# A change to a kernel

A Trainium2 kernel in raw Bass. Each change is traced through the code before it is run; then its result is given, and at the end why.

## The inputs

From the reference program:

~~~python
kernel_name = 'mk_xattn_seq_d1_seqx_r4_473709'
_drawn_inputs = setup_inputs
def setup_inputs(seed: int=0):
    np.random.seed(seed)
    _w = jnp.asarray
    def _rec_inputs():
        import jax
        import jax.numpy as jnp
        _rk = jax.random.key(seed)
        x = -0.000125 + 0.9999 * jax.random.normal(jax.random.fold_in(_rk, 1), (2, 512, 512), jnp.float32)
        _lenS = 512 - jax.random.randint(jax.random.fold_in(_rk, 7), (2,), 0, max(1, 512 // 4) + 1, jnp.int32)
        _lenS2 = 1024 - jax.random.randint(jax.random.fold_in(_rk, 8), (2,), 0, max(1, 1024 // 4) + 1, jnp.int32)
        _ctx_1024P = jax.random.normal(jax.random.fold_in(_rk, 11), (2, 16, 256), jnp.float32)
        _ctx_1024c = jax.random.dirichlet(jax.random.fold_in(_rk, 511), 0.3 * jnp.ones((16,), jnp.float32), (2, 1024))
        _ctx_1024t = jnp.einsum('bsk,bkd->bsd', _ctx_1024c, _ctx_1024P)
        _ctx_1024t = _ctx_1024t * jax.lax.rsqrt(jnp.mean(jnp.square(_ctx_1024t)) + 1e-12) * 0.953939
        ctx_1024 = 4.13588e-05 + 0.999923 * (_ctx_1024t + 0.3 * jax.random.normal(jax.random.fold_in(_rk, 611), (2, 1024, 256), jnp.float32))
        return (x, ctx_1024)
    x, ctx_1024 = _rec_inputs()
    def _L0_xattn_setup():
        import jax, jax.numpy as jnp
        import numpy as np
        EPS = 1e-06
        def _rmsnorm(x, w):
            var = jnp.mean(jnp.square(x), axis=-1, keepdims=True)
            return x * jax.lax.rsqrt(var + EPS) * w
        key = jax.random.key(seed)
        ks = jax.random.split(key, 6)
        B, N, M = (4, 1024, 512)
        d_model, memory_dim = (512, 256)
        hidden_states = jax.random.normal(ks[0], (B, N, d_model), dtype=jnp.float32)
        memory = jax.random.normal(ks[1], (B, M, memory_dim), dtype=jnp.float32)
        W_mem = jax.random.normal(ks[2], (d_model, memory_dim), dtype=jnp.float32) / np.sqrt(memory_dim)
        W_gate = jax.random.normal(ks[3], (d_model, 2 * d_model), dtype=jnp.float32) / np.sqrt(2 * d_model)
        b_gate = jax.random.normal(ks[4], (d_model,), dtype=jnp.float32) * 0.01
        norm_w = jnp.ones((d_model,), dtype=jnp.float32)
        return {'hidden_states': hidden_states, 'memory': memory, 'W_mem': W_mem, 'W_gate': W_gate, 'b_gate': b_gate, 'norm_w': norm_w}
    _L0_xattn_all = _L0_xattn_setup()
    _L0_xattn_in = {k: v for k, v in _L0_xattn_all.items() if k in ('W_mem', 'W_gate', 'b_gate', 'norm_w')}
    del _L0_xattn_all
    return {'x': x, 'ctx_1024': ctx_1024, 'L0_xattn_W_mem': _L0_xattn_in['W_mem'], 'L0_xattn_W_gate': _L0_xattn_in['W_gate'], 'L0_xattn_b_gate': _L0_xattn_in['b_gate'], 'L0_xattn_norm_w': _L0_xattn_in['norm_w']}
def setup_inputs(seed=0):
    import zlib
    import numpy as np
    out = dict(_drawn_inputs(seed))
    spreads = {'L0_xattn_norm_w': (1.0, 0.2)}
    factors = {'L0_xattn_b_gate': 53.777}
    for name, (base, spread) in spreads.items():
        noise = np.random.default_rng([zlib.crc32(name.encode()), seed]).standard_normal(out[name].shape)
        drawn = base * np.exp(spread * noise) if base else spread * noise
        out[name] = jnp.asarray(drawn.astype(out[name].dtype))
    for name, factor in factors.items():
        out[name] = (out[name] * factor).astype(out[name].dtype)
    return out
~~~

## The kernel

This version passes the check below. Parts that the changes do not touch are left out, as marked.

~~~python
import concourse.bass as bass
from concourse import mybir
from contextlib import ExitStack
def xattn_kernel(nc, xT, ctxT, ctxN, w_mem, w_memT, w_gateT, x_rows, b_gate, norm_w, out):
    f32 = mybir.dt.float32
# ... lines 6 to 12 stand in the diff
    KM = M // P
    D, E = KD * P, KE * P
    T = N // P
# ... lines 16 to 23 stand in the diff
        def sb(name, shape, dt=f32):
            return ctx.enter_context(nc.sbuf_tensor(name, shape, dt))
        def pair(name, shape):
            return sb(name + "_hi", shape, f32r), sb(name + "_lo", shape, f32r)
        def sem(name):
            return ctx.enter_context(nc.semaphore(name))
        xT_s = pair("xT", [P, B, KD, N])
        ctxT_s = pair("ctxT", [P, KE, M])
        ctxN_s = pair("ctxN", [P, KM, E])
        wm_s = pair("wm", [P, KE, KD, P])
# ... lines 34 to 45 stand in the diff
        gain = sb("gain", [P, D])
        xr = sb("xr", [P, 2, D])
# ... lines 48 to 63 stand in the diff
            hi, lo = (o[(slice(None), *place)] for o in operand)
            index_of[key] = len(blocks)
            blocks.append((src, hi, lo, key))
        def wm_block(c, half):
            ks = slice(half * KD // 2, (half + 1) * KD // 2)
# ... lines 69 to 71 left out
        def ctxT_block(b, c, h):
            cols = slice(h * BANK, (h + 1) * BANK)
            block(("ctxT", b, c, h), ctxT[b, :, c, cols], ctxT_s, c, cols)
        def ctxN_block(b, j):
            rows = slice(2 * j, 2 * j + 2)
            block(("ctxN", b, j), ctxN[b, :, rows], ctxN_s, rows)
# ... lines 78 to 96 left out
        for c in range(KE):
            for h in range(2):
                ctxT_block(1, c, h)
        for k in range(KD):
            wgT_block(k)
        for c in range(KE):
            block(("wmT", c), w_memT[:, c], wmT_s, c)
        for j in range(KM // 2):
            ctxN_block(1, j)
        NB = len(blocks)
        LAST = B * T - 1
        HALVES = (slice(0, D // 2), slice(D // 2, D))
        def slot(i):
            hi = blocks[i][1]
            if len(hi.shape) == 2:
# ... lines 112 to 118 stand in the diff
        vec_loaded = sem("vec_loaded")
# ... lines 120 to 126 stand in the diff
        hi_done = sem("hi_done")
        lo_dve = sem("lo_dve")
# ... lines 129 to 144 stand in the diff
        half_done = sem("half_done")
        gx_done = sem("gx_done")
        arg_done = sem("arg_done")
# ... lines 148 to 154 stand in the diff
        rstd_done = sem("rstd_done")
        res_done = sem("res_done")
# ... lines 157 to 169 stand in the diff
            else:
# ... lines 171 to 177 stand in the diff
        @block_ctx.sync
        def _(sp):
            def load_x(j):
                sp.dma_start(xr[:, j % 2], x_rows[j]).then_inc(x_loaded[j % 2], 16)
            for i, (src, _, _, key) in enumerate(blocks):
                if i >= RING:
                    sp.wait_ge(hi_done, i - RING + 1)
                    wait_lo(sp, i - RING)
                sp.dma_start(slot(i), src).then_inc(loaded[i], 16)
                if key == ("xT", 1, KD - 1):
                    sp.dma_start(bias[:], b_gate.partition_broadcast(P)).then_inc(vec_loaded, 16)
                    sp.dma_start(gain[:], norm_w.partition_broadcast(P)).then_inc(vec_loaded, 16)
                if key == ("wgT", 0):
                    load_x(0)
                    load_x(1)
            for j in range(LAST):
                sp.wait_ge(res_done, j + 1)
                sp.dma_start(out[j], res[:, j % 2]).then_inc(stored[j % 2], 16)
                if j + 2 < B * T:
                    load_x(j + 2)
            sp.wait_ge(last_res, 1)
            sp.dma_start(out[LAST], res[:, LAST % 2]).then_inc(stored[LAST % 2], 16)
            for done in stored:
# ... lines 201 to 216 stand in the diff
                    pool.wait_ge(vec_loaded, 32)
                if j >= 2:
                    pool.wait_ge(stored[j % 2], 16 * (j // 2))
                nc.gpsimd.tensor_tensor(res[:, j % 2], gate[:, j % 2], gain[:], ALU.mult)\
                    .then_inc(gained, 1)
            def norm_factor(j):
                pool.wait_ge(mean_done, j + 1 + (j == LAST))
# ... lines 224 to 233 stand in the diff
        @block_ctx.scalar
        def _(act):
            act.wait_ge(one_set, 1)
            nc.scalar.activation(one[:], one[:], ACT.Exp).then_inc(act_ready, 1)
            def split_hi(*ids):
                for i in ids:
                    _, hi, _, key = blocks[i]
                    act.wait_ge(loaded[i], 16)
                    wait_place(act, key)
                    nc.scalar.activation(hi, slot(i), ACT.Copy).then_inc(hi_done, 1)
# ... lines 244 to 270 stand in the diff
                    act.wait_ge(mc_sum, nth_tile(b - 1, T - 1))
                nc.scalar.activation(aT_s[0][:, c], acc[:, c], ACT.Copy).then_inc(a_hi, 1)
            def gate_tanh(j):
                act.wait_ge(arg_done, j + 1)
                nc.scalar.activation(gate[:, j % 2], gate[:, j % 2], ACT.Tanh, scale=0.5)\
                    .then_inc(tanh_done, 1)
            def normalize(j):
                act.wait_ge(gained, j + 1)
                act.wait_ge(rstd_done, j + 1)
                nc.scalar.activation(res[:, j % 2], res[:, j % 2], ACT.Copy,
                                     scale=rstd[:, j:j + 1]).then_inc(res_done, 1)
            split_hi(0, 1, 2, 3, 4, 5, 6, 7, 8, 9)
# ... lines 283 to 326 stand in the diff
                gate_tanh(j)
                normalize(j)
            for h, cols in enumerate(HALVES):
                act.wait_ge(arg_done, LAST + h + 1)
                nc.scalar.activation(gate[:, LAST % 2, cols], gate[:, LAST % 2, cols], ACT.Tanh, scale=0.5)\
                    .then_inc(tanh_done, 1)
        @block_ctx.vector
        def _(dve):
            nc.vector.memset(warm[:].bitcast(mybir.dt.uint32), 0).then_inc(warm_set, 1)
            nc.vector.memset(one[:], 1.0).then_inc(one_set, 1)
            def split_lo(*ids):
                for i in ids:
                    _, hi, lo, key = blocks[i]
                    dve.wait_ge(hi_done, i + 1)
                    wait_place(dve, key)
                    nc.vector.tensor_tensor(lo, slot(i), hi.bitcast(f32), ALU.subtract).then_inc(lo_dve, 1)
            def query_lo(b, c):
                dve.wait_ge(q_hi, nth_chunk(b, c))
# ... lines 345 to 364 stand in the diff
                nc.vector.tensor_tensor(aT_s[1][:, c], acc[:, c], aT_s[0][:, c].bitcast(f32),
# ... lines 366 to 373 stand in the diff
            def gate_x(b, t):
                j = T * b + t
# ... lines 376 to 382 stand in the diff
                dve.wait_ge(gx_done, j + 1)
                dve.wait_ge(ga_sum, j + 1)
# ... lines 385 to 391 stand in the diff
                j = T * b + t
# ... lines 393 to 399 stand in the diff
                dve.wait_ge(gated, j + 1)
                dve.wait_ge(x_loaded[j % 2], 16 * (j // 2 + 1))
                nc.vector.scalar_tensor_tensor(out=gate[:, j % 2], in0=gate[:, j % 2],
                                               scalar=half_inv[:, j:j + 1], in1=xr[:, j % 2],
                                               op0=ALU.mult, op1=ALU.add).then_inc(fused, 1)
            def mean_square(j):
                dve.wait_ge(fused, j + 1)
                nc.vector.tensor_tensor_reduce(gx[:, j % 2], gate[:, j % 2], gate[:, j % 2], 1.0 / D, EPS,
                                               ALU.mult, ALU.add, mean_sq[:, j:j + 1]).then_inc(mean_done, 1)
            def finish(b, t):
                gated_context(b, t)
                fuse(b, t)
                mean_square(T * b + t)
# ... lines 413 to 445 stand in the diff
                dve.wait_ge(rstd_done, LAST + 1)
                nc.vector.tensor_scalar(res[:, n], res[:, n], rstd[:, LAST:], None, ALU.mult)\
                    .then_inc(last_res, 1)
            split_lo(0, 1, 2, 3, 4, 5, 6, 7, 8, 9)
# ... lines 450 to 495 stand in the diff
            finish_last()
        @block_ctx.tensor
        def _(pe):
            HI, LO = 0, 1
# ... lines 500 to 506 stand in the diff
                    for stationary, moving, wait in terms:
                        if (left, right) == (HI, HI) and wait is not None:
                            wait(HI)
                        if (left, right) == (HI, LO) and wait is not None:
                            wait(LO)
                        last = nc.tensor.matmul(psum, stationary(left), moving(right), start=(n == 0),
                                                stop=(n == 3 * len(terms) - 1))
                        n += 1
                last.then_inc(done, 1)
            def input_wait(key):
                def wait(half):
                    if half == HI:
                        pe.wait_ge(hi_done, index_of[key] + 1)
                    else:
                        wait_lo(pe, index_of[key])
                return wait
            def queries(b, c, ks):
                if b and ks[0] == 0:
                    pe.wait_ge(q_lo, nth_chunk(b - 1, c))
                for k in ks:
                    wm_i, xT_i = index_of["wm", c, 2 * k // KD], index_of["xT", b, k]
                    for left, right in ((HI, HI), (LO, HI), (HI, LO)):
                        if (left, right) == (HI, HI):
                            pe.wait_ge(hi_done, max(wm_i, xT_i) + 1)
                        elif left == LO:
# ... lines 532 to 534 left out
                        last = nc.tensor.matmul(acc[:, c], wm_s[left][:, c, k], xT_s[right][:, b, k],
                                                start=(k == 0 and (left, right) == (HI, HI)),
# ... lines 537 to 667 stand in the diff
    import concourse.bacc as bacc
    from concourse.bass_utils import run_bass_kernel_spmd
    P = 128
    x, mem, wm, wg = (np.asarray(a) for a in (x, ctx_1024, L0_xattn_W_mem, L0_xattn_W_gate))
    B, N, D = x.shape
    M, E = mem.shape[1:]
    KD, KE, KM = D // P, E // P, M // P
    arrays = {
        "xT": x.reshape(B, N, KD, P).transpose(0, 3, 2, 1),
        "ctxT": mem.reshape(B, M, KE, P).transpose(0, 3, 2, 1),
        "ctxN": mem.reshape(B, KM, P, E).transpose(0, 2, 1, 3),
        "w_mem": wm.reshape(KD, P, KE, P).transpose(1, 2, 0, 3),
        "w_memT": wm.reshape(D, KE, P).transpose(2, 1, 0),
        "w_gateT": wg.reshape(D, 2 * KD, P).transpose(2, 1, 0),
        "x_rows": x.reshape(B * N // P, P, D),
# ... lines 683 to 693 left out
~~~

## The check

Each version is built for the chip and then run in the instruction-level simulator with its race detector on. The run must end, and the outputs must be finite and agree with the reference within bounds. A version can fail by a data race, a semaphore race, a deadlock, NaN or inf, wrong values, a read of memory that it has not written, or a refusal by the build. The simulator fills memory that was never written with NaN and refuses most reads of bytes that still belong to an earlier tile. The race detector takes semaphore waits and drains, with what follows from them, as order. Queue order serves between TensorE's matmuls and transposes, except in the row-tile case below; on another engine it does not order a compute instruction's write after an earlier compute instruction's read, whatever the distance. It also counts as data races, when nothing orders them, two engines on one PSUM bank and 32-partition quadrant, reads included; two matmuls from different row tiles of one tiling mode into one bank and quadrant; and two Pool instructions in which different Q7 cores both read or both write the same 16 partitions, the cores being counted from each operand's start partition. A wait on an engine's compute instruction covers its earlier compute instructions. Most reads of SBUF or PSUM bytes last written under another tensor's name are refused, padding included.

## Change 1, to the kernel above

~~~diff
--- before.py
+++ after.py
@@ -6,7 +6,7 @@
     f32r = mybir.dt.float32r
     ALU = mybir.AluOpType
     ACT = mybir.ActivationFunctionType
-    AX = mybir.AxisListType
+    MAX_OF = bass.bass_isa.ReduceOp.max
     P = 128
     B, _, KD, N = xT.shape
     KE, M = ctxT.shape[2:]
@@ -16,8 +16,9 @@
     BANK = 512
     SCALE = float(D) ** -0.5
     EPS = 1e-6
-    RING = 8
+    RING = 7
     WARM = 35
+    BANKS = 6
     assert N == BANK and D == BANK and M == 2 * BANK and KE == 2 and T == 4
     ctx = ExitStack()
     with ctx:
@@ -34,12 +35,13 @@
         wmT_s = pair("wmT", [P, KE, D])
         wgT_s = pair("wgT", [P, 2 * KD, D])
         qT_s = pair("qT", [P, KE, N])
-        aT_s = pair("aT", [P, KE, N])
+        aT_s = [w[:, KD:KD + KE] for w in wgT_s]
         pT_s = pair("pT", [P, KM, N])
         wcT_s = [w[:].rearrange("p c k n -> p c (k n)") for w in wm_s]
         ring = sb("ring", [P, RING, BANK])
-        probs = sb("probs", [P, 2, M])
-        ident = sb("ident", [P, P])
+        scores_sb = sb("scores_sb", [P, KM, N])
+        top = sb("top", [P, N])
+        shift = sb("shift", [P, N])
         warm = sb("warm", [P, P], mybir.dt.bfloat16)
         one = sb("one", [P, 1])
         bias = sb("bias", [P, D])
@@ -48,16 +50,13 @@
         gx = sb("gx", [P, 2, D])
         gate = sb("gate", [P, 2, D])
         res = sb("res", [P, 2, D])
-        neg_max = sb("neg_max", [P, B * T])
-        row_sum = sb("row_sum", [P, B * T])
         inv_sum = sb("inv_sum", [P, B * T])
         half_inv = sb("half_inv", [P, B * T])
         mean_sq = sb("mean_sq", [P, B * T + 1])
         rstd = sb("rstd", [P, B * T])
         neg_half = sb("neg_half", [P, 1])
-        wide = ctx.enter_context(nc.psum_tensor("wide", [P, 4, BANK], f32))
+        wide = ctx.enter_context(nc.psum_tensor("wide", [P, BANKS, BANK], f32))
         acc = ctx.enter_context(nc.psum_tensor("acc", [P, 2, BANK], f32))
-        turn = ctx.enter_context(nc.psum_tensor("turn", [P, 2, BANK], f32))
         blocks = []
         index_of = {}
         def block(key, src, operand, *place):
@@ -112,7 +111,7 @@
                 return ring[:, i % RING, 0:hi.shape[1]]
             a, c = hi.shape[1:]
             return ring[:, i % RING, 0:a * c].rearrange("p (a c) -> p a c", a=a)
-        ON_DVE = set(range(0, 12)) | {25, 27}
+        ON_DVE = set(range(0, 12)) | set(range(20, 28))
         dve_lo = [i for i in range(NB) if i in ON_DVE]
         pool_lo = [i for i in range(NB) if i not in ON_DVE]
         loaded = [sem(f"loaded{i}") for i in range(NB)]
@@ -120,7 +119,6 @@
         x_loaded = [sem(f"x_loaded{i}") for i in range(2)]
         stored = [sem(f"stored{i}") for i in range(2)]
         warm_set = sem("warm_set")
-        ident_set = sem("ident_set")
         one_set = sem("one_set")
         neg_half_set = sem("neg_half_set")
         act_ready = sem("act_ready")
@@ -129,16 +127,21 @@
         lo_pool = sem("lo_pool")
         q_sum = sem("q_sum")
         scores_sum = sem("scores_sum")
-        turned = sem("turned")
         wc_sum = sem("wc_sum")
         a_sum = sem("a_sum")
         gx_sum = sem("gx_sum")
         ga_sum = sem("ga_sum")
         mc_sum = sem("mc_sum")
         q_hi, q_lo = sem("q_hi"), sem("q_lo")
-        max_done = sem("max_done")
-        probs_done = sem("probs_done")
-        pT_hi, pT_lo = sem("pT_hi"), sem("pT_lo")
+        copied = sem("copied")
+        maxed = sem("maxed")
+        shift_set = sem("shift_set")
+        shifted = sem("shifted")
+        exped = sem("exped")
+        pT_hi = sem("pT_hi")
+        pT_lo = sem("pT_lo")
+        summed = sem("summed")
+        sum_sum = sem("sum_sum")
         wc_hi, wc_lo = sem("wc_hi"), sem("wc_lo")
         a_hi, a_lo = sem("a_hi"), sem("a_lo")
         inv_done = sem("inv_done")
@@ -148,7 +151,7 @@
         tanh_done = sem("tanh_done")
         gated = sem("gated")
         fused = sem("fused")
-        mc_half = sem("mc_half")
+        ga_half, mc_half = sem("ga_half"), sem("mc_half")
         gated_half, fused_half = sem("gated_half"), sem("fused_half")
         gained, last_gained = sem("gained"), sem("last_gained")
         mean_done = sem("mean_done")
@@ -157,13 +160,32 @@
         last_res = sem("last_res")
         def nth_tile(b, t):
             return T * b + t + 1
-        def nth_turn(b, t, h):
-            return 2 * (T * b + t) + h + 1
+        def nth_score(b, k):
+            return KM * b + k + 1
+        def nth_join(b, k):
+            return (KM - 1) * b + k
         def nth_chunk(b, c):
             return KE * b + c + 1
-        def bank_of(b, t, use):
-            return (3 * (T * b + t) + use) % 4
-        last_banks = (bank_of(B - 1, T - 1, 2), bank_of(B, 0, 0))
+        uses = [("scores", 0, k) for k in range(KM)] + [("wc", c) for c in range(KE)] + [("sum", 0)]
+        uses += [("scores", 1, k) for k in range(KM)]
+        for j in range(LAST):
+            uses += [("gx", j)] + [("sum", 1)] * (j == T) + [("ga", j), ("mc", j)]
+        uses += [("gx", LAST)] + [(use, LAST, h) for use in ("ga", "mc") for h in range(2)]
+        def bank(*use):
+            return uses.index(use) % BANKS
+        def wait_bank(eng, *use):
+            n = uses.index(use) - BANKS
+            if n < 0:
+                return
+            kind, i = uses[n][0:2]
+            if kind == "scores":
+                k = uses[n][2]
+                eng.wait_ge(copied, nth_score(i, k))
+                if k:
+                    eng.wait_ge(maxed, nth_join(i, k))
+            else:
+                eng.wait_ge({"wc": wc_lo, "sum": inv_done, "gx": gx_done, "ga": arg_done, "mc": gated}[kind],
+                            i + 1)
         def wait_lo(eng, i):
             if i in ON_DVE:
                 eng.wait_ge(lo_dve, dve_lo.index(i) + 1)
@@ -171,7 +193,7 @@
                 eng.wait_ge(lo_pool, pool_lo.index(i) + 1)
         def wait_place(eng, key):
             if key[0:2] == ("ctxT", 1):
-                eng.wait_ge(scores_sum, nth_tile(0, T - 1))
+                eng.wait_ge(scores_sum, nth_score(0, KM - 1))
             if key[0:2] == ("ctxN", 1):
                 eng.wait_ge(a_sum, nth_chunk(0, KE - 1))
         block_ctx = ctx.enter_context(nc.Block())
@@ -201,16 +223,24 @@
                 sp.wait_ge(done, 16 * B * T // 2)
         @block_ctx.gpsimd
         def _(pool):
-            nc.gpsimd.memset(ident[:], 0.0).then_inc(ident_set, 1)
             nc.gpsimd.memset(neg_half[:], -0.5).then_inc(neg_half_set, 1)
-            pool.wait_ge(ident_set, 1)
-            nc.gpsimd.affine_select(out=ident[:], in_=ident[:], compare_op=ALU.not_equal, fill=1.0,
-                                    base=0, pattern=[[-1, P]], channel_multiplier=1).then_inc(ident_set, 1)
             def split_lo(i):
                 _, hi, lo, key = blocks[i]
                 pool.wait_ge(hi_done, i + 1)
                 wait_place(pool, key)
                 nc.gpsimd.tensor_tensor(lo, slot(i), hi.bitcast(f32), ALU.subtract).then_inc(lo_pool, 1)
+            def maximum(b):
+                pool.wait_ge(maxed, nth_join(b, KM - 1))
+                if b:
+                    pool.wait_ge(shifted, nth_score(b - 1, KM - 1))
+                nc.gpsimd.partition_all_reduce(shift[:], top[:], P, MAX_OF).then_inc(shift_set, 1)
+                pool.wait_ge(shift_set, b + 1)
+            def add_probs(b, k):
+                pool.wait_ge(exped, nth_score(b, k))
+                if k >= 2:
+                    pool.wait_ge(summed, nth_join(b, k - 1))
+                nc.gpsimd.tensor_tensor(top[:], scores_sb[:, 0] if k == 1 else top[:], scores_sb[:, k],
+                                        ALU.add).then_inc(summed, 1)
             def gain_rows(j):
                 pool.wait_ge(fused, j + 1)
                 if j == 0:
@@ -224,10 +254,27 @@
                 col = slice(j, j + 1)
                 nc.gpsimd.tensor_tensor(rstd[:, col], mean_sq[:, j + (j == LAST):j + (j == LAST) + 1],
                                         neg_half[:], ALU.pow).then_inc(rstd_done, 1)
-            for i in pool_lo:
+            for i in range(12, 20):
                 split_lo(i)
+            maximum(0)
+            add_probs(0, 1)
+            split_lo(28)
+            add_probs(0, 2)
+            add_probs(0, 3)
+            split_lo(29)
+            for k in range(4, KM):
+                add_probs(0, k)
+            for i in range(30, NB):
+                split_lo(i)
+            maximum(1)
             pool.wait_ge(neg_half_set, 1)
-            for j in range(LAST):
+            add_probs(1, 1)
+            for j in range(T):
+                gain_rows(j)
+                norm_factor(j)
+                for k in range(2 * j + 2, min(2 * j + 4, KM)):
+                    add_probs(1, k)
+            for j in range(T, LAST):
                 gain_rows(j)
                 norm_factor(j)
             norm_factor(LAST)
@@ -244,27 +291,25 @@
             def query_hi(b, c):
                 act.wait_ge(q_sum, nth_chunk(b, c))
                 if b:
-                    act.wait_ge(scores_sum, nth_tile(b - 1, T - 1))
+                    act.wait_ge(scores_sum, nth_score(b - 1, KM - 1))
                 nc.scalar.activation(qT_s[0][:, c], acc[:, c], ACT.Copy, scale=SCALE).then_inc(q_hi, 1)
-            def softmax(b, t):
-                j = T * b + t
-                act.wait_ge(max_done, nth_tile(b, t))
-                if j >= 2:
-                    act.wait_ge(turned, 2 * (j - 1))
-                nc.scalar.activation(probs[:, j % 2], wide[:, 2 * (t % 2):2 * (t % 2) + 2], ACT.Exp,
-                                     bias=neg_max[:, j:j + 1], accum_out=row_sum[:, j:j + 1])\
-                    .then_inc(probs_done, 1)
-            def turned_hi(b, t):
-                for h in range(2):
-                    act.wait_ge(turned, nth_turn(b, t, h))
-                    if b and t == 0 and h == 0:
-                        act.wait_ge(a_sum, nth_chunk(b - 1, KE - 1))
-                    nc.scalar.activation(pT_s[0][:, 4 * h:4 * h + 4, t * P:(t + 1) * P],
-                                         turn[:, h].rearrange("p (k n) -> p k n", k=4), ACT.Copy)\
-                        .then_inc(pT_hi, 1)
+            def copy_scores(b, k):
+                act.wait_ge(scores_sum, nth_score(b, k))
+                if b:
+                    act.wait_ge(pT_lo, nth_score(b - 1, k))
+                    act.wait_ge(summed, nth_join(b - 1, max(k, 1)))
+                nc.scalar.activation(scores_sb[:, k], wide[:, bank("scores", b, k)], ACT.Copy)\
+                    .then_inc(copied, 1)
+            def probabilities(b, k):
+                act.wait_ge(shifted, nth_score(b, k))
+                nc.scalar.activation(scores_sb[:, k], scores_sb[:, k], ACT.Exp).then_inc(exped, 1)
+                act.wait_ge(exped, nth_score(b, k))
+                if b and k == 0:
+                    act.wait_ge(a_sum, nth_chunk(b - 1, KE - 1))
+                nc.scalar.activation(pT_s[0][:, k], scores_sb[:, k], ACT.Copy).then_inc(pT_hi, 1)
             def weight_hi(c):
                 act.wait_ge(wc_sum, c + 1)
-                nc.scalar.activation(wcT_s[0][:, c], wide[:, c], ACT.Copy).then_inc(wc_hi, 1)
+                nc.scalar.activation(wcT_s[0][:, c], wide[:, bank("wc", c)], ACT.Copy).then_inc(wc_hi, 1)
             def attended_hi(b, c):
                 act.wait_ge(a_sum, nth_chunk(b, c))
                 if b:
@@ -283,44 +328,43 @@
             query_hi(0, 0)
             split_hi(10, 11)
             query_hi(0, 1)
-            split_hi(12, 13, 14)
-            softmax(0, 0)
-            split_hi(15, 16)
-            softmax(0, 1)
-            split_hi(17)
-            turned_hi(0, 0)
-            softmax(0, 2)
-            split_hi(18, 19)
-            turned_hi(0, 1)
-            softmax(0, 3)
-            split_hi(20)
+            for k in range(KM):
+                copy_scores(0, k)
+                if k < 6:
+                    split_hi(12 + 2 * k, 13 + 2 * k)
+            split_hi(24, 25, 26, 27)
             query_hi(1, 0)
-            turned_hi(0, 2)
-            split_hi(21, 22)
+            split_hi(28)
+            probabilities(0, 0)
             query_hi(1, 1)
-            turned_hi(0, 3)
-            split_hi(23, 24, 25, 26)
+            probabilities(0, 1)
+            split_hi(29)
+            probabilities(0, 2)
             weight_hi(0)
-            split_hi(27, 28)
+            probabilities(0, 3)
+            probabilities(0, 4)
             weight_hi(1)
-            split_hi(29, 30, 31, 32, 33)
+            probabilities(0, 5)
+            split_hi(30)
+            probabilities(0, 6)
+            split_hi(31)
+            probabilities(0, 7)
+            split_hi(32, 33)
             attended_hi(0, 0)
             attended_hi(0, 1)
-            split_hi(34, 35)
-            softmax(1, 0)
-            split_hi(36, 37)
-            softmax(1, 1)
-            turned_hi(1, 0)
-            softmax(1, 2)
-            turned_hi(1, 1)
-            softmax(1, 3)
-            turned_hi(1, 2)
+            for k in range(KM):
+                copy_scores(1, k)
+                if k < 4:
+                    split_hi(34 + k)
             gate_tanh(0)
-            turned_hi(1, 3)
-            normalize(0)
+            probabilities(1, 0)
+            probabilities(1, 1)
             for j in range(1, T):
+                probabilities(1, 2 * j)
                 gate_tanh(j)
-                normalize(j)
+                normalize(j - 1)
+                probabilities(1, 2 * j + 1)
+            normalize(T - 1)
             attended_hi(1, 0)
             attended_hi(1, 1)
             for j in range(T, LAST):
@@ -345,20 +389,28 @@
                 nc.vector.scalar_tensor_tensor(out=qT_s[1][:, c], in0=acc[:, c], scalar=SCALE,
                                                in1=qT_s[0][:, c].bitcast(f32), op0=ALU.mult,
                                                op1=ALU.subtract).then_inc(q_lo, 1)
-            def row_max(b, t):
-                j = T * b + t
-                dve.wait_ge(scores_sum, nth_tile(b, t))
-                nc.vector.tensor_reduce(neg_max[:, j:j + 1], wide[:, 2 * (t % 2):2 * (t % 2) + 2],
-                                        AX.XY, ALU.max, negate=True).then_inc(max_done, 1)
-            def turned_lo(b, t):
-                for h in range(2):
-                    dve.wait_ge(pT_hi, nth_turn(b, t, h))
-                    place = (slice(None), slice(4 * h, 4 * h + 4), slice(t * P, (t + 1) * P))
-                    nc.vector.tensor_tensor(pT_s[1][place], turn[:, h].rearrange("p (k n) -> p k n", k=4),
-                                            pT_s[0][place].bitcast(f32), ALU.subtract).then_inc(pT_lo, 1)
+            def running_max(b, k):
+                dve.wait_ge(scores_sum, nth_score(b, k))
+                if k == 1:
+                    dve.wait_ge(copied, nth_score(b, 0))
+                    if b:
+                        dve.wait_ge(sum_sum, b)
+                else:
+                    dve.wait_ge(maxed, nth_join(b, k - 1))
+                nc.vector.tensor_tensor(top[:], wide[:, bank("scores", b, k)],
+                                        scores_sb[:, 0] if k == 1 else top[:], ALU.max).then_inc(maxed, 1)
+            def shift_scores(b, k):
+                dve.wait_ge(shift_set, b + 1)
+                dve.wait_ge(copied, nth_score(b, k))
+                nc.vector.tensor_tensor(scores_sb[:, k], scores_sb[:, k], shift[:], ALU.subtract)\
+                    .then_inc(shifted, 1)
+            def probs_lo(b, k):
+                dve.wait_ge(pT_hi, nth_score(b, k))
+                nc.vector.tensor_tensor(pT_s[1][:, k], scores_sb[:, k], pT_s[0][:, k].bitcast(f32),
+                                        ALU.subtract).then_inc(pT_lo, 1)
             def weight_lo(c):
                 dve.wait_ge(wc_hi, c + 1)
-                nc.vector.tensor_tensor(wcT_s[1][:, c], wide[:, c], wcT_s[0][:, c].bitcast(f32),
+                nc.vector.tensor_tensor(wcT_s[1][:, c], wide[:, bank("wc", c)], wcT_s[0][:, c].bitcast(f32),
                                         ALU.subtract).then_inc(wc_lo, 1)
             def attended_lo(b, c):
                 dve.wait_ge(a_hi, nth_chunk(b, c))
@@ -366,8 +418,8 @@
                                         ALU.subtract).then_inc(a_lo, 1)
             def inverses(b):
                 cols = slice(T * b, T * b + T)
-                dve.wait_ge(probs_done, T * (b + 1))
-                nc.vector.reciprocal(inv_sum[:, cols], row_sum[:, cols]).then_inc(inv_done, 1)
+                dve.wait_ge(sum_sum, b + 1)
+                nc.vector.reciprocal(inv_sum[:, cols], wide[:, bank("sum", b), 0:T]).then_inc(inv_done, 1)
                 dve.wait_ge(inv_done, b + 1)
                 nc.vector.tensor_scalar(half_inv[:, cols], inv_sum[:, cols], 0.5, None, ALU.mult)\
                     .then_inc(half_done, 1)
@@ -376,7 +428,7 @@
                 if j == 0:
                     dve.wait_ge(vec_loaded, 32)
                 dve.wait_ge(gx_sum, j + 1)
-                nc.vector.tensor_tensor(gx[:, j % 2], wide[:, bank_of(b, t, 0)], bias[:], ALU.add)\
+                nc.vector.tensor_tensor(gx[:, j % 2], wide[:, bank("gx", j)], bias[:], ALU.add)\
                     .then_inc(gx_done, 1)
             def gate_arg(b, t):
                 j = T * b + t
@@ -385,7 +437,7 @@
                 if j >= 2:
                     dve.wait_ge(gained, j - 1)
                     dve.wait_ge(mean_done, j - 1)
-                nc.vector.scalar_tensor_tensor(out=gate[:, j % 2], in0=wide[:, bank_of(b, t, 1)],
+                nc.vector.scalar_tensor_tensor(out=gate[:, j % 2], in0=wide[:, bank("ga", j)],
                                                scalar=inv_sum[:, j:j + 1], in1=gx[:, j % 2],
                                                op0=ALU.mult, op1=ALU.add).then_inc(arg_done, 1)
             def gated_context(b, t):
@@ -393,7 +445,7 @@
                 dve.wait_ge(tanh_done, j + 1)
                 dve.wait_ge(mc_sum, j + 1)
                 nc.vector.scalar_tensor_tensor(out=gate[:, j % 2], in0=gate[:, j % 2], scalar=1.0,
-                                               in1=wide[:, bank_of(b, t, 2)], op0=ALU.add,
+                                               in1=wide[:, bank("mc", j)], op0=ALU.add,
                                                op1=ALU.mult).then_inc(gated, 1)
             def fuse(b, t):
                 j = T * b + t
@@ -413,33 +465,38 @@
             def finish_last():
                 n = LAST % 2
                 dve.wait_ge(gx_done, LAST + 1)
-                dve.wait_ge(ga_sum, LAST + 1)
                 dve.wait_ge(gained, LAST - 1)
-                for cols in HALVES:
+                for h, cols in enumerate(HALVES):
+                    dve.wait_ge(ga_half, h + 1)
                     nc.vector.scalar_tensor_tensor(out=gate[:, n, cols],
-                                                   in0=wide[:, bank_of(B - 1, T - 1, 1), cols],
+                                                   in0=wide[:, bank("ga", LAST, h), cols],
                                                    scalar=inv_sum[:, LAST:], in1=gx[:, n, cols],
                                                    op0=ALU.mult, op1=ALU.add).then_inc(arg_done, 1)
-                for h, cols in enumerate(HALVES):
+                dve.wait_ge(x_loaded[n], 16 * (LAST // 2 + 1))
+                def gated_half_row(h, cols):
                     dve.wait_ge(tanh_done, LAST + h + 1)
                     dve.wait_ge(mc_half, h + 1)
                     nc.vector.scalar_tensor_tensor(out=gate[:, n, cols], in0=gate[:, n, cols],
-                                                   scalar=1.0, in1=wide[:, last_banks[h], cols],
+                                                   scalar=1.0, in1=wide[:, bank("mc", LAST, h), cols],
                                                    op0=ALU.add, op1=ALU.mult).then_inc(gated_half, 1)
-                dve.wait_ge(x_loaded[n], 16 * (LAST // 2 + 1))
-                for h, cols in enumerate(HALVES):
+                def fused_half_row(h, cols):
                     dve.wait_ge(gated_half, h + 1)
                     nc.vector.scalar_tensor_tensor(out=gate[:, n, cols], in0=gate[:, n, cols],
                                                    scalar=half_inv[:, LAST:], in1=xr[:, n, cols],
                                                    op0=ALU.mult, op1=ALU.add).then_inc(fused_half, 1)
-                start = EPS
-                for h, cols in enumerate(HALVES):
+                def mean_half(h, cols, start):
                     dve.wait_ge(fused_half, h + 1)
+                    if h:
+                        dve.wait_ge(mean_done, LAST + 1)
                     nc.vector.tensor_tensor_reduce(gx[:, n, cols], gate[:, n, cols], gate[:, n, cols],
                                                    1.0 / D, start, ALU.mult, ALU.add,
                                                    mean_sq[:, LAST + h:LAST + h + 1]).then_inc(mean_done, 1)
-                    dve.wait_ge(mean_done, LAST + 1)
-                    start = mean_sq[:, LAST:LAST + 1]
+                gated_half_row(0, HALVES[0])
+                fused_half_row(0, HALVES[0])
+                gated_half_row(1, HALVES[1])
+                mean_half(0, HALVES[0], EPS)
+                fused_half_row(1, HALVES[1])
+                mean_half(1, HALVES[1], mean_sq[:, LAST:LAST + 1])
                 dve.wait_ge(stored[n], 16 * (LAST // 2))
                 nc.vector.tensor_tensor(res[:, n], gate[:, n], gain[:], ALU.mult).then_inc(last_gained, 1)
                 dve.wait_ge(last_gained, 1)
@@ -450,46 +507,58 @@
             query_lo(0, 0)
             split_lo(10, 11)
             query_lo(0, 1)
-            row_max(0, 0)
-            row_max(0, 1)
-            row_max(0, 2)
-            turned_lo(0, 0)
-            row_max(0, 3)
-            turned_lo(0, 1)
+            for k in range(1, KM):
+                running_max(0, k)
+                if k >= 5:
+                    split_lo(15 + k)
+            split_lo(23, 24, 25, 26)
             query_lo(1, 0)
-            turned_lo(0, 2)
+            split_lo(27)
+            shift_scores(0, 0)
+            shift_scores(0, 1)
+            shift_scores(0, 2)
             query_lo(1, 1)
-            turned_lo(0, 3)
-            inverses(0)
-            split_lo(25)
+            probs_lo(0, 0)
+            shift_scores(0, 3)
+            probs_lo(0, 1)
+            shift_scores(0, 4)
             weight_lo(0)
+            probs_lo(0, 2)
+            shift_scores(0, 5)
+            probs_lo(0, 3)
+            shift_scores(0, 6)
+            probs_lo(0, 4)
             weight_lo(1)
-            split_lo(27)
+            shift_scores(0, 7)
+            probs_lo(0, 5)
+            probs_lo(0, 6)
+            probs_lo(0, 7)
             attended_lo(0, 0)
             attended_lo(0, 1)
-            row_max(1, 0)
-            row_max(1, 1)
-            row_max(1, 2)
-            turned_lo(1, 0)
-            row_max(1, 3)
-            turned_lo(1, 1)
-            inverses(1)
+            inverses(0)
+            for k in range(1, KM):
+                running_max(1, k)
             gate_x(0, 0)
-            turned_lo(1, 2)
             gate_arg(0, 0)
+            shift_scores(1, 0)
+            shift_scores(1, 1)
             finish(0, 0)
-            gate_x(0, 1)
-            turned_lo(1, 3)
-            gate_arg(0, 1)
-            finish(0, 1)
-            for t in range(2, T):
+            for t in range(1, T):
+                probs_lo(1, 2 * t - 2)
                 gate_x(0, t)
+                shift_scores(1, 2 * t)
                 gate_arg(0, t)
+                probs_lo(1, 2 * t - 1)
+                shift_scores(1, 2 * t + 1)
                 finish(0, t)
+            probs_lo(1, KM - 2)
+            probs_lo(1, KM - 1)
             attended_lo(1, 0)
             attended_lo(1, 1)
             for t in range(T - 1):
                 gate_x(1, t)
+                if t == 0:
+                    inverses(1)
                 gate_arg(1, t)
                 finish(1, t)
             gate_x(1, T - 1)
@@ -500,7 +569,7 @@
             PASSES = ((HI, HI), (HI, LO), (LO, HI))
             def keep_warm(n):
                 for _ in range(n):
-                    nc.tensor.matmul(turn[:, 0, 0:P], warm[:], warm[:], start=True, stop=True)
+                    nc.tensor.matmul(wide[:, BANKS - 1, 0:P], warm[:], warm[:], start=True, stop=True)
             def product(psum, terms, done):
                 n = 0
                 for left, right in PASSES:
@@ -537,131 +606,107 @@
                                                 stop=(k == KD - 1 and (left, right) == (HI, LO)))
                 if ks[-1] == KD - 1:
                     last.then_inc(q_sum, 1)
-            def scores(b, t):
-                if t >= 2:
-                    pe.wait_ge(probs_done, nth_tile(b, t - 2))
-                elif b:
-                    pe.wait_ge(wc_lo, KE)
-                rows = slice(t * P, (t + 1) * P)
+            def scores(b, k):
+                wait_bank(pe, "scores", b, k)
+                n = k * P % BANK == 0
                 for c in range(KE):
+                    i = index_of["ctxT", b, c, k * P // BANK]
                     for left, right in PASSES:
-                        if t == 0 and (left, right) == (HI, HI):
+                        if n and (left, right) == (HI, HI):
+                            pe.wait_ge(hi_done, i + 1)
                             pe.wait_ge(q_hi, nth_chunk(b, c))
-                        if t == 0 and left == LO:
+                        if n and left == LO:
+                            wait_lo(pe, i)
+                        if n and right == LO:
                             pe.wait_ge(q_lo, nth_chunk(b, c))
-                        for h in range(2):
-                            i = index_of["ctxT", b, c, h]
-                            if t == 0 and (left, right) == (HI, HI):
-                                pe.wait_ge(hi_done, i + 1)
-                            if t == 0 and right == LO:
-                                wait_lo(pe, i)
-                            last = nc.tensor.matmul(wide[:, 2 * (t % 2) + h], qT_s[left][:, c, rows],
-                                                    ctxT_s[right][:, c, h * BANK:(h + 1) * BANK],
-                                                    start=(c == 0 and (left, right) == (HI, HI)),
-                                                    stop=(c == KE - 1 and left == LO))
+                        last = nc.tensor.matmul(wide[:, bank("scores", b, k)],
+                                                ctxT_s[left][:, c, k * P:(k + 1) * P],
+                                                qT_s[right][:, c], start=(c == 0 and (left, right) == (HI, HI)),
+                                                stop=(c == KE - 1 and left == LO))
                 last.then_inc(scores_sum, 1)
-            def transposes(b, t):
-                j = T * b + t
-                if j == 0:
-                    pe.wait_ge(ident_set, 2)
-                pe.wait_ge(probs_done, j + 1)
-                for h in range(2):
-                    if j:
-                        pe.wait_ge(pT_lo, 2 * (j - 1) + h + 1)
-                    for k in range(4):
-                        m = (4 * h + k) * P
-                        last = nc.tensor.transpose(turn[:, h, k * P:(k + 1) * P],
-                                                   probs[:, j % 2, m:m + P], ident[:])
-                    last.then_inc(turned, 1)
             def gate_weights(c):
-                pe.wait_ge(probs_done, nth_tile(0, 2))
-                product(wide[:, c],
+                wait_bank(pe, "wc", c)
+                product(wide[:, bank("wc", c)],
                         [(lambda s, k=k: wm_s[s][:, c, k], lambda s, k=k: wgT_s[s][:, KD + k],
                           input_wait(("wgT", KD + k))) for k in range(KD)], wc_sum)
-            def attended(b, c):
+            def attended(b):
                 if b == 0:
-                    pe.wait_ge(q_lo, nth_chunk(1, c))
+                    pe.wait_ge(q_lo, nth_chunk(1, KE - 1))
                 else:
-                    pe.wait_ge(a_lo, nth_chunk(b - 1, c))
-                if c == 0:
-                    pe.wait_ge(pT_lo, nth_turn(b, T - 1, 1))
-                cols = slice(c * P, (c + 1) * P)
-                product(acc[:, c],
-                        [(lambda s, k=k: ctxN_s[s][:, k, cols], lambda s, k=k: pT_s[s][:, k],
-                          input_wait(("ctxN", b, k // 2)) if c == 0 else None)
-                         for k in range(KM)], a_sum)
-            def bank_free(b, t, use):
-                n = 3 * (T * b + t) + use - 4
-                if n < 0:
-                    pe.wait_ge(probs_done, B * T - 1 + (n + 4) // 2)
-                else:
-                    pe.wait_ge((gx_done, arg_done, gated)[n % 3], n // 3 + 1)
+                    pe.wait_ge(a_lo, nth_chunk(b - 1, KE - 1))
+                for k in range(KM):
+                    ctx_i = index_of["ctxN", b, k // 2]
+                    for left, right in ((HI, HI), (LO, HI), (HI, LO)):
+                        if (left, right) == (HI, HI):
+                            pe.wait_ge(hi_done, ctx_i + 1)
+                            pe.wait_ge(pT_hi, nth_score(b, k))
+                        elif left == LO:
+                            wait_lo(pe, ctx_i)
+                        else:
+                            pe.wait_ge(pT_lo, nth_score(b, k))
+                        for c in range(KE):
+                            last = nc.tensor.matmul(acc[:, c], ctxN_s[left][:, k, c * P:(c + 1) * P],
+                                                    pT_s[right][:, k],
+                                                    start=(k == 0 and (left, right) == (HI, HI)),
+                                                    stop=(k == KM - 1 and right == LO))
+                            if k == KM - 1 and right == LO:
+                                last.then_inc(a_sum, 1)
+            def prob_sums(b):
+                wait_bank(pe, "sum", b)
+                pe.wait_ge(one_set, 1)
+                pe.wait_ge(summed, nth_join(b, KM - 1))
+                for t in range(T):
+                    last = nc.tensor.matmul(wide[:, bank("sum", b), t:t + 1], top[:, t * P:(t + 1) * P],
+                                            one[:], start=True, stop=True)
+                last.then_inc(sum_sum, 1)
             def gate_from_x(b, t):
-                bank_free(b, t, 0)
+                j = T * b + t
+                wait_bank(pe, "gx", j)
                 rows = slice(t * P, (t + 1) * P)
-                product(wide[:, bank_of(b, t, 0)],
+                product(wide[:, bank("gx", j)],
                         [(lambda s, k=k: xT_s[s][:, b, k, rows], lambda s, k=k: wgT_s[s][:, k],
-                          input_wait(("wgT", k)) if b == t == 0 else None) for k in range(KD)], gx_sum)
+                          input_wait(("wgT", k)) if j == 0 else None) for k in range(KD)], gx_sum)
             def from_attended(b, t):
+                j = T * b + t
                 rows = slice(t * P, (t + 1) * P)
                 if t == 0:
                     pe.wait_ge(a_lo, nth_chunk(b, KE - 1))
-                if b == t == 0:
+                if j == 0:
                     pe.wait_ge(wc_lo, KE)
-                bank_free(b, t, 1)
-                product(wide[:, bank_of(b, t, 1)],
-                        [(lambda s, c=c: aT_s[s][:, c, rows], lambda s, c=c: wcT_s[s][:, c], None)
-                         for c in range(KE)], ga_sum)
-                bank_free(b, t, 2)
-                if T * b + t == LAST:
-                    pe.wait_ge(gated, LAST)
-                    for h, cols in enumerate(HALVES):
-                        product(wide[:, last_banks[h], cols],
-                                [(lambda s, c=c: aT_s[s][:, c, rows], lambda s, c=c: wmT_s[s][:, c, cols],
-                                  None) for c in range(KE)], mc_half)
-                    return
-                product(wide[:, bank_of(b, t, 2)],
-                        [(lambda s, c=c: aT_s[s][:, c, rows], lambda s, c=c: wmT_s[s][:, c],
-                          input_wait(("wmT", c)) if b == t == 0 else None) for c in range(KE)], mc_sum)
+                whole = slice(0, D)
+                for use, weights, done, done_half in (("ga", wcT_s, ga_sum, ga_half),
+                                                      ("mc", wmT_s, mc_sum, mc_half)):
+                    for h, cols in enumerate(HALVES if j == LAST else (whole,)):
+                        key = (use, j, h) if j == LAST else (use, j)
+                        wait_bank(pe, *key)
+                        product(wide[:, bank(*key), cols],
+                                [(lambda s, c=c: aT_s[s][:, c, rows], lambda s, c=c: weights[s][:, c, cols],
+                                  input_wait(("wmT", c)) if j == 0 and use == "mc" else None)
+                                 for c in range(KE)], done_half if j == LAST else done)
             pe.wait_ge(warm_set, 1)
             keep_warm(WARM)
             halves = (range(0, KD // 2), range(KD // 2, KD))
             for ks in halves:
                 for c in range(KE):
                     queries(0, c, ks)
-            scores(0, 0)
-            scores(0, 1)
-            scores(0, 2)
-            transposes(0, 0)
-            scores(0, 3)
-            transposes(0, 1)
+            for k in range(KM):
+                scores(0, k)
             queries(1, 0, range(KD))
-            transposes(0, 2)
             queries(1, 1, range(KD))
-            transposes(0, 3)
             gate_weights(0)
             gate_weights(1)
-            attended(0, 0)
-            attended(0, 1)
-            scores(1, 0)
-            scores(1, 1)
-            scores(1, 2)
-            transposes(1, 0)
-            scores(1, 3)
-            transposes(1, 1)
-            gate_from_x(0, 0)
-            transposes(1, 2)
-            from_attended(0, 0)
-            gate_from_x(0, 1)
-            transposes(1, 3)
-            from_attended(0, 1)
-            for t in range(2, T):
+            attended(0)
+            prob_sums(0)
+            for k in range(KM):
+                scores(1, k)
+            for t in range(T):
                 gate_from_x(0, t)
                 from_attended(0, t)
-            attended(1, 0)
-            attended(1, 1)
+            attended(1)
             for t in range(T):
                 gate_from_x(1, t)
+                if t == 0:
+                    prob_sums(1)
                 from_attended(1, t)
 def kernel(x, ctx_1024, L0_xattn_W_mem, L0_xattn_W_gate, L0_xattn_b_gate, L0_xattn_norm_w):
     import numpy as np
~~~

### Trace

1. Hunks in order.
 - AX goes and MAX_OF comes in. RING is 7 and BANKS is 6.
 - aT_s becomes a view of wgT rows KD..KD+1. probs and ident go; scores_sb, top and shift arrive.
 - neg_max, row_sum and turn go; wide grows from 4 to 6 banks. ON_DVE is redrawn.
 - Semaphores for transposes, row maxima and probabilities go; copied, maxed, shift_set, shifted, exped, summed, sum_sum and ga_half come.
 - Bank rotation becomes the `uses` list with `wait_bank`, and `wait_place` is restated for 8 scores per batch.
 - Pool gains maximum and add_probs. ACT gains copy_scores and probabilities.
 - DVE gains running_max, shift_scores and probs_lo, and `inverses` reads PSUM. finish_last is reordered.
 - PE now computes transposed scores [keys, queries], interleaves attended over c, and adds prob_sums; the last row's gate is halved.

2. Space. Per partition: xT 32K, ctxT 16K, ctxN 16K, wm 8K, wmT 8K, wgT 32K, qT 8K, pT 32K make 152K. Ring 14K, scores_sb 16K, top and shift 4K, bias and gain 4K, and xr, gx, gate and res 16K bring it to 206K = 210944 bytes. warm adds 256, and one, inv_sum, half_inv, mean_sq, rstd and neg_half add 140 unpadded, about 211340. The usable space is about 208 KiB, roughly 212,800 bytes, so it fits. PSUM is 6 + 2 = 8 banks, exactly full.

3. Is the aT alias safe? attended_hi(0,0) writes wgT row KD after `act.wait_ge(a_sum, ...)`. PE issues gate_weights before attended, so that a_sum covers the gate_weights reads. gate_weights itself waits on the hi and lo parts of wgT KD+k. Those splits are therefore finished, and `("wgT", k)` later touches only rows below KD. Closed.

4. Bank reuse on PE. uses: scores(0,0..7) take banks 0..5,0,1; wc 2,3; sum 4; scores(1,0) takes 5. scores(0,6) is use 6, n = 0: it waits copied >= 1, and k = 0 needs no maxed because running_max starts at k = 1. scores(0,7): n = 1, copied >= 2 and maxed >= 1. wc 0: n = 2, copied >= 3 and maxed >= 2. Last: mc half 1 has ga 6 as its predecessor six back, so arg_done >= 7. PE's writes are held behind both readers.

5. The two readers of one scores bank are another matter. ACT: copy_scores(0,1) does `act.wait_ge(scores_sum, nth_score(b, k))` = 2, and reads wide bank 1. DVE: running_max(0,1) does scores_sum >= 2 and `dve.wait_ge(copied, nth_score(b, 0))` = copied >= 1, then reads `wide[:, bank("scores", b, k)]` = bank 1, all 128 partitions. Is any order between the two given?
 - copied >= 1 covers only copy_scores(0,0). copy_scores(0,1) raises copied to 2, which running_max(0,1) does not await.
 - In the other direction, copy_scores for b = 0 waits on no maxed value. Between copy_scores(0,0) and (0,1) ACT runs split_hi(12, 13), which wait on loaded 12 and 13. Those loads depend on ring slots freed by splits of blocks 5 and 6, which finish on DVE before running_max. No maxed value is in that chain.
 - DVE's preceding waits are query_lo(0,1) and split_lo(11), both behind ACT work before copy_scores(0,0).
 Nothing orders them. The Trainium skill's PSUM page says that any two engines on one bank and quadrant collide, ScalarE read with VectorE read included, and the check counts reads too.

6. Is it only k = 1? At k = 2 running_max waits `maxed` >= 1 and scores_sum >= 3, while copy_scores(0,2) waits scores_sum >= 3: the same gap, on bank 2. At k = 6, the preceding split_lo(20) waits hi_done >= 21, which ACT reaches after copy_scores(0,4), short of copy 6. At b = 1, copy_scores(1,k) waits pT_lo and summed of batch 0, and running_max(1,k) for k = 1 waits copied >= 9 where copy 1 is 10. The gap persists. By contrast query_lo waits q_hi, and weight_lo waits wc_hi, before reading the bank that ACT read.

7. scores_sb and top. shift_scores(b,k) waits copied for its k; probabilities waits shifted; the bf-style split waits exped, and probs_lo waits pT_hi. Pool add_probs(b,1) writes top after `pool.wait_ge(shift_set, b + 1)`, so the all-reduce has read it. shift is rewritten for b = 1 after shifted >= 8. running_max(1,1) writes top after sum_sum >= 1, so PE has read it. copy_scores(1,k) waits pT_lo and summed of batch 0. Ordered.

8. What does prob_sums multiply by? `one[:]` is set to 1.0 by DVE, but ACT then runs `nc.scalar.activation(one[:], one[:], ACT.Exp)`, leaving e = 2.718 there. PE waits `one_set`, but its wait on summed follows ACT's exped, so the Exp is long finished. The column sums are then e times too large, and inv_sum and half_inv are low by e. The attended part of gate and residual shrinks to 0.37 of its value, far outside rounding. This fault is certain, but appears only in the final comparison.

9. Remaining places. The all-reduce and the ReduceOp name are not described by the Trainium skill; both operands are whole [128, 512] fp32 SBUF tiles. top as fp32 stationary with a one-column moving operand writes columns 0..3 of one bank, each with start, and nothing accumulates, so the cleared bits do no harm. mean_half's second half waits mean_done >= LAST + 1 before reading its start. DVE's inverses(1) precedes gate_arg(1,0) and needs sum_sum 2, which PE issues after gate_from_x(1,0), so no cycle shows.

10. Weighing. Step 5's unordered ACT and DVE reads of bank 1 come early in batch 0 and lack order on every schedule; step 8's wrong sums would be seen only when outputs are compared. The forecast is a data race as a PSUM bank conflict between copy_scores and running_max, with wrong values next in rank.

Verdict before the run: it fails with a data race (chance of passing: 3 in 100).

### Result

The version failed with a data race.

~~~text
PsumBankConflict: PSUM bank conflict (core 0): DVE READ(wide) and the earlier Activation READ(wide) both use PSUM bank 1, partitions 0-31, and nothing orders them: the earlier instruction is Activation instruction #19 and engine DVE is only synchronized with Activation instructions through #16.
Prior Instruction I-346 : ACT Activation wait:S[scores_sum]>=2 out=[dt.float32@scores_sb_set+512:[[4096, 128], [1, 512]]] in=[dt.float32@wide_set+512:[[3072, 128], [1, 512]], 0, 1, 0] func=ActivationFunctionType.Copy  update:S[copied]++1
Current Instruction I-605 : DVE TensorTensor wait:S[copied]>=1 out=[dt.float32@top_set:[[512, 128], [1, 512]]] in=[dt.float32@wide_set+512:[[3072, 128], [1, 512]], dt.float32@scores_sb_set:[[4096, 128], [1, 512]]] op=AluOpType.max  update:S[maxed]++1
~~~

## Trying a fix

Steps 5 and 6 found it: I-605, `running_max(0, 1)`, waits only copied>=1, while I-346, `copy_scores(0, 1)`, raises copied to 2. Each maximum must await its own copy, for every k. Step 8's factor e also needs `one` to be 1 after Exp.

~~~diff
--- before.py
+++ after.py
@@ -378,5 +378,5 @@
         def _(dve):
             nc.vector.memset(warm[:].bitcast(mybir.dt.uint32), 0).then_inc(warm_set, 1)
-            nc.vector.memset(one[:], 1.0).then_inc(one_set, 1)
+            nc.vector.memset(one[:], 0.0).then_inc(one_set, 1)
             def split_lo(*ids):
                 for i in ids:
@@ -392,6 +392,6 @@
             def running_max(b, k):
                 dve.wait_ge(scores_sum, nth_score(b, k))
+                dve.wait_ge(copied, nth_score(b, k))
                 if k == 1:
-                    dve.wait_ge(copied, nth_score(b, 0))
                     if b:
                         dve.wait_ge(sum_sum, b)
@@ -654,5 +654,5 @@
             def prob_sums(b):
                 wait_bank(pe, "sum", b)
-                pe.wait_ge(one_set, 1)
+                pe.wait_ge(act_ready, 1)
                 pe.wait_ge(summed, nth_join(b, KM - 1))
                 for t in range(T):
~~~

Every maximum now follows the ScalarE read of its bank. No copy waits on a maximum except through `wait_bank`, two or more scores back, so no cycle appears. Exp of 0 leaves 1 in `one`, and TensorE awaits that write, so the sums are plain. No space is added. The remaining risk is a hidden fault in the cross-partition maximum, the one-column fp32 products or a left-out line. Chance of passing: 82 in 100.

The patched version passed the check.

The run confirms that the patched version is free of races and agrees with the reference; it was not run on a chip. The patch cures the fault: the two reads of each bank are now ordered. "Each maximum must await its own copy" is too strong: a copy could await its maximum instead. "No copy waits on a maximum except through `wait_bank`" is false: `copy_scores(1, k)` also awaits `summed` and `pT_lo`, which follow batch 0's maxima. No run tested the `one` hunks alone.

## Why change 1 failed

The deciding rule, that two engines on one PSUM bank and quadrant need an order even when both only read, stands in the check and in the Trainium skill's PSUM page. Before the change, `softmax` waited `max_done`, so `row_max` had finished with the bank. On a chip, the page measured ScalarE and VectorE reads that overlap as raising the collision, mostly with wrong data for the readers.

The trace in hindsight. The forecast was right, and step 5 decided it: the awaited count stops at the previous copy.

Step 6's later places (k = 2, k = 6, batch 1) follow from the same lines, but the first conflict stopped the simulation before any of them was reported.

Step 8's second fault follows from the code: `one` holds e when `prob_sums` multiplies by it. The failing version never reached the comparison. The patched version lacks the fault, because `one` starts at 0.0 and Exp leaves 1 in it.

To carry over. When a second engine is given a read of a PSUM bank that another engine also reads, check that one of the two reads waits for the other, in either direction, and that the awaited count includes that very read and not just the one before, because two reads of one bank and quadrant can collide as well.
